# Macaron block: mixture feed-forward, chunked gated delta attention, mixture feed-forward

A Trainium2 kernel in raw Bass, and a series of changes to it. Each change is traced through the code, then its result is given.

The kernel keeps the residual stream in `xres` and runs layer norm, a routed mixture feed-forward, chunked recurrent attention and a second feed-forward, then stores `xres` from the sync queue. Each engine has its own hand-written queue, and counting semaphores are the only order between queues. For the weight matmuls the operands are split into a high and a low part, and `acc3` sums three products of those parts into a PSUM bank. In `feed_forward`, four chunks of 512 tokens each take 13 hidden steps: the tensor queue makes `h` and up products, scalar applies Silu, vector forms `p` and `a`, scalar and gpsimd split `a` into `ahi` and `alo`, and `down` accumulates into `ps[:, 6:8, :]`. Thresholds start from `steps = HT * NCHUNK * f + i * HT`, so one set of semaphores counts through both feed-forwards.

## The inputs

The reference program's inputs, by name, type and shape:

~~~text
L0_attn_hidden_states: float32 [8, 256, 256]
L0_attn_Wq: float32 [256, 192]
L0_attn_Wk: float32 [256, 192]
L0_attn_Wv: float32 [256, 384]
L0_attn_Wa: float32 [256, 6]
L0_attn_Wb: float32 [256, 6]
L0_attn_Wg: float32 [256, 384]
L0_attn_Wo: float32 [384, 256]
L0_attn_conv_wq: float32 [192, 4]
L0_attn_conv_wk: float32 [192, 4]
L0_attn_conv_wv: float32 [384, 4]
L0_attn_A_log: float32 [6]
L0_attn_dt_bias: float32 [6]
L0_attn_norm_weight: float32 [64]
L0_ffn_gate_w: float32 [8, 256]
L0_ffn_w1: float32 [8, 256, 176]
L0_ffn_w2: float32 [8, 176, 256]
L0_ffn_w3: float32 [8, 256, 176]
L0_ffn_sw1: float32 [256, 176]
L0_ffn_sw2: float32 [176, 256]
L0_ffn_sw3: float32 [256, 176]
~~~

## The kernel

This version passes the check below. Parts that the changes do not touch are left out, as marked.

~~~python
from contextlib import ExitStack
import concourse.bass as bass
from concourse import mybir
ALU = mybir.AluOpType
ACT = mybir.ActivationFunctionType
AX_X = mybir.AxisListType.X
F32 = mybir.dt.float32
F32R = mybir.dt.float32r
BF16 = mybir.dt.bfloat16
P = 128
B, T, D = 8, 256, 256
CH = 32
NQ = P // CH
NG = B // NQ
NC = T // CH
NT = NG * NC
KD = D // P
NP = NT // 2
TOK = NT * P
E, HID = 8, 176
HT = (E * HID + HID + P - 1) // P
HF = HT * P
CHUNK = 512
NCHUNK = TOK // CHUNK
TPC = CHUNK // P
H, DK, DV = 6, 32, 64
QK, VD = H * DK, H * DV
FEAT = 2 * QK + VD
FM = FEAT // P
GAB = VD + 2 * H
KO = VD // P
INST = NT * H
IH = INST // 32
TAPS = 4
PAD = TAPS - 1
ROUTE = E + 1
EPS = 1e-5
C_ID, C_TRI, C_STR, C_BLK = 0, P, 2 * P, 3 * P
C_INC = 4 * P
C_NST = C_INC + CH
C_TIE = C_NST + CH
C_SEL = C_TIE + E * E
C_ALL = C_SEL + HF
# ... lines 44 to 60 left out
def macaron(nc, x, wq, wk, wv, wg, wa, wb, wo, cwq, cwk, cwv, a_log, dt_bias, nw, gate_w,
# ... lines 62 to 65 left out
    def at(name, off, shape, dt=F32):
        size = 2 if dt == BF16 else 4
        n = size
        for s in shape[1:]:
            n *= s
        assert off + n <= room, (name, off + n, room)
        return nc.alloc_sbuf_tensor_at(name, shape, dt, offset=base + off)
    def sem(name):
        return ctx.enter_context(nc.semaphore(name))
    KB = 1024
# ... lines 76 to 95 left out
    F = (o + 63) // 64 * 64
# ... lines 97 to 102 left out
    WB = 4 * KD * HF
    W2B = 4 * HT * D
    assert WB == W2B
    ffn = []
    for f in range(2):
# ... lines 108 to 110 left out
        for n, name in enumerate(["w2h", "w2l"]):
            t[name] = at(f"{name}_{f}", F + (4 + n) * WB, [P, HT, D], F32R)
        r = F + 6 * WB
        t["r1"] = at(f"r1_{f}", r, [P, KD, HF])
        t["r3"] = at(f"r3_{f}", r + WB, [P, KD, HF])
        t["r2"] = at(f"r2_{f}", r + 2 * WB, [P, HT, D])
        C4 = 4 * CHUNK
        t["s"] = at(f"s_{f}", r, [P, 2, CHUNK])
# ... lines 119 to 145 left out
    FEND = (r + 63) // 64 * 64
# ... lines 147 to 150 left out
    AEND = o + 4 * KO * D
# ... lines 152 to 158 left out
    BR = o
# ... lines 160 to 171 left out
    SL = 4 * INST * CH
# ... lines 173 to 180 left out
    SB = 4 * NG * VD
# ... lines 182 to 195 left out
    o += 12 * INST
    o = max(o, AEND)
    cw = at("cw", o, [P, FM, TAPS])
    o += 4 * FM * TAPS
# ... lines 200 to 205 left out
    X = at("X", 16 * KB, [P, IH, CH, CH])
    U = at("U", 16 * KB + SL, [P, IH, CH, CH])
    S = at("S", 40 * KB, [P, NG, VD])
    R = at("R", 40 * KB + SB, [P, NG, VD])
# ... lines 210 to 213 left out
    ps = ctx.enter_context(nc.psum_tensor("ps", [P, 8, 512], F32))
    tri_out = nc.dram_tensor("tri_out", [NQ, INST, CH, CH], F32, kind="Internal").ap()
    inv_in = nc.dram_tensor("inv_in", [NQ, INST, CH, CH], F32, kind="Internal").ap()
    names = ("x_in const_in rw1 rw3 rw2 rgate rattn small_in x_out tri_w tri_r inv_w inv_r "
             "const_ok wh_ok wl_ok wgt_hi wgt_lo attn_hi attn_lo wo_sc "
             "ln_var ln_sd xn_ok tr_ok xhi_ok xlo_ok "
             "sc_ok sig_ok scT_ok c3_ok c3T_ok cT_ok "
             "h_ok uc_ok silu_ok p_ok a_ok ahi_ok alo_ok ystep y_ok res_ok "
             "padz cbz pj_ok pj_ev conv_ok tq_ok tq_ev gt_ok gt_ev dch "
             "l2_ss l2_sd z_ok ez_ok w_ok lnw_ok g_ok cum_ok ge_ok rhsd_ok dec_ok beta_ok kb_ok qk_ok "
# ... lines 224 to 226 left out
    def gview(r):
        return r.rearrange("p (c b t) -> p c b t", c=TPC, b=NQ)
    def acc3(pe, dst, lh, ll, rh, rl, start, stop, **kw):
        pe.matmul(dst, ll, rh, start=start, stop=False, **kw)
        pe.matmul(dst, lh, rl, start=False, stop=False, **kw)
        return pe.matmul(dst, lh, rh, start=False, stop=stop, **kw)
    block = ctx.enter_context(nc.Block())
    @block.sync
    def _(sp):
# ... lines 236 to 241 left out
        def load_ffn(f):
            t = ffn[f]
            RT = E * HID
            for k in range(KD):
                sp.dma_start(t["gr"][:, k, :], gate_w[k * P:(k + 1) * P, :]).then_inc(s["rgate"], 16)
            for key, w, sw, sm in (("r1", w1, sw1, "rw1"), ("r3", w3, sw3, "rw3")):
                for k in range(KD):
                    sp.dma_start(t[key][:, k, 0:RT].rearrange("p (e h) -> p e h", e=E),
                                 w[:, k * P:(k + 1) * P, :].rearrange("e p h -> p e h")).then_inc(s[sm], 16)
                    sp.dma_start(t[key][:, k, RT:RT + HID], sw[k * P:(k + 1) * P, :]).then_inc(s[sm], 16)
            n = RT // P
            sp.dma_start(t["r2"][:, 0:n, :],
                         w2.rearrange("e h d -> (e h) d").rearrange("(n p) d -> p n d", p=P)).then_inc(s["rw2"], 16)
            sp.dma_start(t["r2"][:, n, :], sw2[0:P, :]).then_inc(s["rw2"], 16)
            sp.wait_ge(s["padz"], 3 * (f + 1))
            sp.dma_start(t["r2"][0:HID - P, n + 1, :], sw2[P:HID, :]).then_inc(s["rw2"], 16)
# ... lines 258 to 268 left out
        for w, rows in ((cwq, QK), (cwk, QK), (cwv, VD)):
            done = 0
            while done < rows:
                m, p0 = divmod(row, P)
                n = min(P - p0, rows - done)
                sp.dma_start(cw[p0:p0 + n, m, :], w[done:done + n, :]).then_inc(s["small_in"], 16)
                done += n
                row += n
        sp.dma_start(alog[:, :], a_log).then_inc(s["small_in"], 16)
        sp.dma_start(dtb[:, :], dt_bias).then_inc(s["small_in"], 16)
        for r in range(P // DV):
            sp.dma_start(nwt[r * DV:(r + 1) * DV, :], nw).then_inc(s["small_in"], 16)
        sp.wait_ge(s["gm_ev"], INST // 8)
        for q in range(NQ):
            sp.dma_start(tri_out[q].rearrange("n s t -> s n t"),
                         ltn[CH * q:CH * q + CH, :, :]).then_inc(s["tri_w"], 16)
        sp.wait_ge(s["tri_w"], 16 * NQ)
        sp.dma_start(X[:, :, :, :].rearrange("p h s t -> p (h s t)"),
                     tri_out.rearrange("q (n h) s t -> (q n) (h s t)", h=IH)).then_inc(s["tri_r"], 16)
        sp.wait_ge(s["inv_ok"], 1)
        sp.dma_start(inv_in.rearrange("q (n h) s t -> (q n) (h s t)", h=IH),
                     U[:, :, :, :].rearrange("p h s t -> p (h s t)")).then_inc(s["inv_w"], 16)
        sp.wait_ge(s["inv_w"], 16)
        for q in range(NQ):
            sp.dma_start(tt[CH * q:CH * q + CH, :, :],
                         inv_in[q].rearrange("n s t -> s n t")).then_inc(s["inv_r"], 16)
        sp.wait_ge(s["o_ok"], NC)
        sp.wait_ge(s["S_ok"], NC - 1)
        sp.wait_ge(s["wo_ev"], NT)
        load_ffn(1)
        sp.dma_start(ffn[1]["sT"][:, 0:HF], consts[:, C_SEL:C_ALL]).then_inc(s["const_in"], 16)
        sp.wait_ge(s["res_ok"], 2 * NCHUNK)
        for b in range(B):
            g, q = divmod(b, NQ)
            sp.dma_start(out[b].rearrange("(c t) d -> t c d", t=CH),
                         xres[CH * q:CH * q + CH, g * NC:(g + 1) * NC, :]).then_inc(s["x_out"], 16)
        sp.wait_ge(s["x_out"], 16 * B)
    @block.tensor
    def _(pe):
        def layernorm(ph):
            if ph == 0:
                pe.wait_ge(s["const_in"], 32)
            for n in range(NT):
                m = n // 2
                pe.wait_ge(s["xn_ok"], NT * ph + n + 1)
                if n % 2 == 0 and m >= 4:
                    pe.wait_ge(s["xlo_ok"], NP * ph + m - 3)
                for k in range(KD):
                    mm = pe.transpose(ps[:, m % 4, k * 2 * P + (n % 2) * P:k * 2 * P + (n % 2) * P + P],
                                      xn[:, n % 4, k * P:(k + 1) * P], ident[:, C_ID:C_ID + P])
                mm.then_inc(s["tr_ok"], 1)
        def route(f):
            t = ffn[f]
            ph = 2 * f
            pe.wait_ge(s["xlo_ok"], NP * (ph + 1))
            pe.wait_ge(s["wgt_lo"], f + 1)
            for i in range(NCHUNK):
                for k in range(KD):
                    c = slice(i * CHUNK, (i + 1) * CHUNK)
                    mm = acc3(pe, ps[0:E, i, :], t["gh"][:, k, :], t["gl"][:, k, :], xhi[:, k, c], xlo[:, k, c],
                              k == 0, k == KD - 1)
                mm.then_inc(s["sc_ok"], 1)
            pe.wait_ge(s["sig_ok"], NCHUNK * (f + 1))
            for n in range(NT):
                mm = pe.transpose(ps[:, 4, n * E:(n + 1) * E], t["sT"][0:E, n * P:(n + 1) * P],
                                  ident[0:E, C_ID:C_ID + E])
            mm.then_inc(s["scT_ok"], 1)
            pe.wait_ge(s["c3_ok"], f + 1)
            half = NT // 2
            for n in range(NT):
                v = ps[0:3 * ROUTE, 5 + n // half, :].bitcast(BF16)
                mm = pe.transpose(v[:, (n % half) * P:(n % half + 1) * P], t["c3"][:, n, :], identb[:, :])
            mm.then_inc(s["c3T_ok"], 1)
            pe.wait_ge(s["cT_ok"], 2 * (f + 1))
            pe.wait_ge(s["wl_ok"], 3 * (f + 1))
        def feed_forward(f):
            t = ffn[f]
            route(f)
            with pe.Fori(0, NCHUNK) as i:
                c = bass.ds(i * CHUNK, CHUNK)
                steps = HT * NCHUNK * f + i * HT
                def down(j):
                    pe.wait_ge(s["alo_ok"], steps + j + 1)
                    if j == 0:
                        pe.wait_ge(s["res_ok"], i + NCHUNK * f)
                    for q in range(TPC):
                        dst = ps[:, 6 + q // 2, (q % 2) * D:(q % 2 + 1) * D]
                        tok = slice(q * P, (q + 1) * P)
                        mm = acc3(pe, dst, t["ahi"][:, j % 3, tok], t["alo"][:, j % 3, tok],
                                  t["w2h"][:, j, :], t["w2l"][:, j, :],
                                  j == 0 and q % 2 == 0, j == HT - 1, skip_group_check=True)
                    mm.then_inc(s["ystep"], 1)
                for j in range(HT):
                    hid = slice(j * P, (j + 1) * P)
                    pe.wait_ge(s["silu_ok"], steps + max(j - 1, 0))
                    for k in range(KD):
                        mm = acc3(pe, ps[:, j % 2, :], t["w1h"][:, k, hid], t["w1l"][:, k, hid],
                                  xhi[:, k, c], xlo[:, k, c], k == 0, k == KD - 1)
                    mm.then_inc(s["h_ok"], 1)
                    pe.wait_ge(s["a_ok"], steps + max(j - 1, 0))
                    for k in range(KD):
                        acc3(pe, ps[:, 2 + j % 2, :], t["w3h"][:, k, hid], t["w3l"][:, k, hid],
                             xhi[:, k, c], xlo[:, k, c], k == 0, k == KD - 1)
                    pe.matmul(ps[:, 4 + j % 2, :], t["sel"][0:3 * ROUTE, hid], t["cT"][0:3 * ROUTE, c],
                              start=True, stop=True).then_inc(s["uc_ok"], 1)
                    if j >= 2:
                        down(j - 2)
                down(HT - 2)
                down(HT - 1)
        def project():
            pe.wait_ge(s["xlo_ok"], 2 * NP)
            pe.wait_ge(s["attn_lo"], 2)
            def features(m):
                for ch in range(NCHUNK):
                    n = m * NCHUNK + ch
                    if n >= 4:
                        pe.wait_ge(s["pj_ev"], n - 3)
                    c = slice(ch * CHUNK, (ch + 1) * CHUNK)
                    f = slice(m * P, (m + 1) * P)
                    for k in range(KD):
                        mm = acc3(pe, ps[:, n % 4, :], wqkvh[:, k, f], wqkvl[:, k, f], xhi[:, k, c], xlo[:, k, c],
                                  k == 0, k == KD - 1)
                    mm.then_inc(s["pj_ok"], 1)
            def turn(m):
                pe.wait_ge(s["conv_ok"], m + 1)
                for r in range(4):
                    if m > 0:
                        pe.wait_ge(s["tq_ev"], 4 * (m - 1) + r + 1)
                    for i in range(4):
                        g, c = divmod(4 * r + i, NC)
                        mm = pe.transpose(ps[:, 4 + r, i * P:(i + 1) * P],
                                          y[:, g, c, :, :].rearrange("p b t -> p (b t)"),
                                          ident[:, C_ID:C_ID + P])
                    mm.then_inc(s["tq_ok"], 1)
            features(0)
            features(1)
            for m in range(FM):
                turn(m)
                if m + 2 < FM:
                    features(m + 2)
            for n in range(NT):
                pe.wait_ge(s["pj_ev"], FM * NCHUNK)
                if n >= 4:
                    pe.wait_ge(s["gt_ev"], n - 3)
                c = slice(n * P, (n + 1) * P)
                for k in range(KD):
                    mm = acc3(pe, ps[:, n % 4, 0:GAB], xhi[:, k, c], xlo[:, k, c], wgabh[:, k, :], wgabl[:, k, :],
                              k == 0, k == KD - 1)
                mm.then_inc(s["gt_ok"], 1)
# ... lines 418 to 430 left out
        def grams():
# ... lines 432 to 435 left out
            for i in range(INST):
                n, h = divmod(i, H)
                bank = (i // 8) % 8
                if i % 8 == 0 and i >= 64:
                    pe.wait_ge(s["gm_ev"], i // 8 - 7)
                f = slice(h * DK, (h + 1) * DK)
# ... lines 442 to 447 left out
        def chunk_steps():
# ... lines 449 to 452 left out
            def each():
                for g in range(NG):
                    for h in range(H):
                        for q in range(NQ):
                            yield g, h, slice(CH * q, CH * q + CH), slice(h * DV, (h + 1) * DV)
            for c in range(NC):
# ... lines 459 to 483 left out
                for g, h, r, v in each():
                    mm = pe.matmul(ps[r, 4 + g, v], dec[r, (g * NC + c) * H + h, :], dlt[r, g, v],
                                   start=(c == 0 and h == 0), stop=True, skip_group_check=True)
                mm.then_inc(s["o_ok"], 1)
        def output():
            pe.wait_ge(s["wo_sc"], 3)
            pe.wait_ge(s["dlt_ok"], NC)
            for i in range(NT + 1):
                if i < NT:
                    c, g = divmod(i, NG)
                    n = g * NC + c
                    if g == 0:
                        pe.wait_ge(s["on_ok"], c + 1)
                    if i >= 2:
                        pe.wait_ge(s["ol_ok"], i - 1)
                    for k in range(KO):
                        mm = pe.transpose(ps[:, i % 2, k * P:(k + 1) * P],
                                          qkv[:, n, 2 * QK + k * P:2 * QK + (k + 1) * P], ident[:, C_ID:C_ID + P])
                    mm.then_inc(s["ot_ok"], 1)
                if i >= 1:
                    j = i - 1
                    pe.wait_ge(s["ol_ok"], j + 1)
                    if j >= 2:
                        pe.wait_ge(s["wo_ev"], j - 1)
                    for k in range(KO):
                        mm = acc3(pe, ps[:, 2 + j % 2, 0:D], oh[:, j % 2, k, :], ol[:, j % 2, k, :],
                                  woh[:, k, :], wol[:, k, :], k == 0, k == KO - 1)
                    mm.then_inc(s["wo_ok"], 1)
        layernorm(0)
        feed_forward(0)
        layernorm(1)
        project()
        decays()
        grams()
        chunk_steps()
        output()
        layernorm(2)
        feed_forward(1)
    @block.scalar
    def _(act):
        def layernorm(ph):
            act.wait_ge(s["ln_var"], ph + 1)
            act.activation(stdev[:, :], vareps[:, :], ACT.Sqrt).then_inc(s["ln_sd"], 1)
            for m in range(NP):
                act.wait_ge(s["tr_ok"], NT * ph + 2 * m + 2)
                act.copy(xhi[:, :, m * 2 * P:(m + 1) * 2 * P],
                         ps[:, m % 4, :].rearrange("p (k t) -> p k t", k=KD)).then_inc(s["xhi_ok"], 1)
        def split_weights(f):
            t = ffn[f]
            act.wait_ge(s["rgate"], 32 * (f + 1))
            if f == 1:
                act.wait_ge(s["wo_ev"], NT)
            act.copy(t["gh"][:, :, :], t["gr"][:, :, :]).then_inc(s["wgt_hi"], 1)
            act.wait_ge(s["padz"], 3 * (f + 1))
            act.wait_ge(s["rw1"], 64 * (f + 1))
            act.copy(t["w1h"][:, :, :], t["r1"][:, :, :]).then_inc(s["wh_ok"], 1)
            act.wait_ge(s["rw3"], 64 * (f + 1))
            act.copy(t["w3h"][:, :, :], t["r3"][:, :, :]).then_inc(s["wh_ok"], 1)
            act.wait_ge(s["rw2"], 48 * (f + 1))
            act.copy(t["w2h"][:, :, :], t["r2"][:, :, :]).then_inc(s["wh_ok"], 1)
        def feed_forward(f):
            t = ffn[f]
            for i in range(NCHUNK):
                act.wait_ge(s["sc_ok"], NCHUNK * f + i + 1)
                if i == 0:
                    act.wait_ge(s["const_ok"], 2 + f)
                act.activation(t["sT"][0:E, i * CHUNK:(i + 1) * CHUNK], ps[0:E, i, :],
                               ACT.Sigmoid).then_inc(s["sig_ok"], 1)
            act.wait_ge(s["cT_ok"], 2 * (f + 1))
            with act.Fori(0, NCHUNK) as i:
                steps = HT * NCHUNK * f + i * HT
                def high(j):
                    act.wait_ge(s["a_ok"], steps + j + 1)
                    act.wait_ge(s["ystep"], steps + max(j - 2, 0))
                    act.copy(t["ahi"][:, j % 3, :], t["a"][:, j % 2, :]).then_inc(s["ahi_ok"], 1)
                for j in range(HT):
                    act.wait_ge(s["h_ok"], steps + j + 1)
                    act.wait_ge(s["p_ok"], steps + max(j - 1, 0))
                    act.activation(t["s"][:, j % 2, :], ps[:, j % 2, :], ACT.Silu).then_inc(s["silu_ok"], 1)
                    if j >= 1:
                        high(j - 1)
                high(HT - 1)
        def project():
            act.wait_ge(s["rattn"], 16 * 13)
            act.wait_ge(s["res_ok"], NCHUNK)
            act.copy(wqkvh[:, :, :], wqkv_r[:, :, :]).then_inc(s["attn_hi"], 1)
            act.copy(wgabh[:, :, :], wgab_r[:, :, :]).then_inc(s["attn_hi"], 1)
            act.wait_ge(s["wo_sc"], 1)
            act.copy(woh[:, :, :], wo_r[:, :, :]).then_inc(s["wo_sc"], 1)
        def convolve():
            act.wait_ge(s["small_in"], 16 * 11)
            act.wait_ge(s["cbz"], 1)
            def silu_turned(m):
                for r in range(4):
                    act.wait_ge(s["tq_ok"], 4 * m + r + 1)
                    act.activation(qkv[:, 4 * r:4 * r + 4, m * P:(m + 1) * P],
                                   ps[:, 4 + r, :].rearrange("p (n f) -> p n f", n=4),
                                   ACT.Silu).then_inc(s["tq_ev"], 1)
            for m in range(FM):
                for ch in range(NCHUNK):
                    n = m * NCHUNK + ch
                    g, half = divmod(ch, 2)
                    act.wait_ge(s["pj_ok"], n + 1)
                    if m >= 2:
                        act.wait_ge(s["conv_ok"], m - 1)
                    t0 = PAD + half * TPC * CH
                    act.copy(cb[:, m % 2, g * NQ:(g + 1) * NQ, t0:t0 + TPC * CH].rearrange(
                        "p b (c t) -> p c b t", c=TPC), gview(ps[:, n % 4, :])).then_inc(s["pj_ev"], 1)
                if m >= 1:
                    silu_turned(m - 1)
            silu_turned(FM - 1)
            for n in range(NT):
                act.wait_ge(s["gt_ok"], n + 1)
                act.activation(silug[:, n, :], ps[:, n % 4, 0:VD], ACT.Silu)
                act.copy(ab[:, n, :], ps[:, n % 4, VD:GAB]).then_inc(s["gt_ev"], 1)
# ... lines 599 to 617 left out
        def chunk_steps():
            for c in range(NC):
                act.wait_ge(s["d_ok"], c + 1)
                if c > 0:
                    act.wait_ge(s["o_ok"], c)
                act.copy(dlt[:, :, :], ps[:, 2:4, 0:VD]).then_inc(s["dlt_ok"], 1)
                act.wait_ge(s["o_ok"], c + 1)
                act.wait_ge(s["R_ok"], c + 1)
                for g in range(NG):
                    e = act.copy(qkv[:, g * NC + c, 2 * QK:FEAT], ps[:, 4 + g, 0:VD])
                e.then_inc(s["o_ev"], 1)
                act.wait_ge(s["ost_ok"], c + 1)
                act.activation(small["ostd"][:, :, :].rearrange("p n h -> p (n h)")[:, c * NG * H:(c + 1) * NG * H],
                               small["orms"][:, :, :].rearrange("p n h -> p (n h)")[:, c * NG * H:(c + 1) * NG * H],
                               ACT.Sqrt).then_inc(s["osd_ok"], 1)
        def output():
            for i in range(NT):
                act.wait_ge(s["ot_ok"], i + 1)
                if i >= 2:
                    act.wait_ge(s["wo_ok"], i - 1)
                act.copy(oh[:, i % 2, :, :].rearrange("p k t -> p (k t)"),
                         ps[:, i % 2, 0:KO * P]).then_inc(s["oh_ok"], 1)
        split_weights(0)
        layernorm(0)
        feed_forward(0)
        project()
        layernorm(1)
        convolve()
        gates()
        chunk_steps()
        output()
        layernorm(2)
        split_weights(1)
        feed_forward(1)
    @block.gpsimd
    def _(pool):
        def split_weights(f):
            t = ffn[f]
            RT = (E + 1) * HID
            if f == 1:
                pool.wait_ge(s["wo_ev"], NT)
            pool.memset(t["r1"][:, :, RT:HF], 0.0).then_inc(s["padz"], 1)
            pool.memset(t["r3"][:, :, RT:HF], 0.0).then_inc(s["padz"], 1)
            pool.memset(t["r2"][:, HT - 1, :], 0.0).then_inc(s["padz"], 1)
            pool.wait_ge(s["rgate"], 32 * (f + 1))
            pool.wait_ge(s["wgt_hi"], f + 1)
            pool.tensor_tensor(t["gl"][:, :, :], t["gr"][:, :, :], t["gh"][:, :, :].bitcast(F32),
                               ALU.subtract).then_inc(s["wgt_lo"], 1)
            for r, (raw, hi, lo) in enumerate((("r1", "w1h", "w1l"), ("r3", "w3h", "w3l"), ("r2", "w2h", "w2l"))):
                pool.wait_ge(s["wh_ok"], 3 * f + r + 1)
                pool.tensor_tensor(t[lo][:, :, :], t[raw][:, :, :], t[hi][:, :, :].bitcast(F32),
                                   ALU.subtract).then_inc(s["wl_ok"], 1)
        def feed_forward(f):
            t = ffn[f]
            pool.wait_ge(s["cT_ok"], 2 * (f + 1))
            with pool.Fori(0, NCHUNK) as i:
                steps = HT * NCHUNK * f + i * HT
                for j in range(HT):
                    pool.wait_ge(s["ahi_ok"], steps + j + 1)
                    pool.tensor_tensor(t["alo"][:, j % 3, :], t["a"][:, j % 2, :],
                                       t["ahi"][:, j % 3, :].bitcast(F32), ALU.subtract).then_inc(s["alo_ok"], 1)
        def attention():
            pool.wait_ge(s["res_ok"], NCHUNK)
            pool.memset(cb[:, :, :, 0:PAD], 0.0).then_inc(s["cbz"], 1)
            pool.wait_ge(s["attn_hi"], 2)
            pool.tensor_tensor(wqkvl[:, :, :], wqkv_r[:, :, :], wqkvh[:, :, :].bitcast(F32),
                               ALU.subtract).then_inc(s["attn_lo"], 1)
            pool.tensor_tensor(wgabl[:, :, :], wgab_r[:, :, :], wgabh[:, :, :].bitcast(F32),
                               ALU.subtract).then_inc(s["attn_lo"], 1)
            pool.wait_ge(s["wo_sc"], 2)
            pool.tensor_tensor(wol[:, :, :], wo_r[:, :, :], woh[:, :, :].bitcast(F32),
                               ALU.subtract).then_inc(s["wo_sc"], 1)
            pool.wait_ge(s["g_ok"], 1)
            pool.wait_ge(s["tq_ev"], 4 * FM)
            gall = small["g"][:, :, :].rearrange("p n h -> p (n h)")
            pool.tensor_tensor(rhsd[:, :, :], gall.unsqueeze(2).broadcast_to((P, INST, CH)),
                               incl.unsqueeze(1).broadcast_to((P, INST, CH)), ALU.mult).then_inc(s["rhsd_ok"], 1)
            pool.wait_ge(s["beta_ok"], 1)
            pool.wait_ge(s["qk_ok"], 1)
            pool.tensor_tensor(kb[:, :, :].rearrange("p n (h d) -> p n h d", h=H),
                               qkv[:, :, QK:2 * QK].rearrange("p n (h d) -> p n h d", h=H),
                               small["beta"][:, :, :].unsqueeze(3).broadcast_to((P, NT, H, DK)),
                               ALU.mult).then_inc(s["kb_ok"], 1)
            pool.wait_ge(s["cum_ok"], 1 + INST * CH // 512)
            pool.wait_ge(s["dec_ok"], INST * CH // 512)
            pool.tensor_tensor(ltn[:, :, :], dec[:, :, :], nstrict.unsqueeze(1).broadcast_to((P, INST, CH)),
                               ALU.mult).then_inc(s["mask_ok"], 1)
            pool.wait_ge(s["mask_ok"], 1)
            pool.tensor_tensor(dec[:, :, :], dec[:, :, :], incl.unsqueeze(1).broadcast_to((P, INST, CH)),
                               ALU.mult).then_inc(s["mask_ok"], 1)
            pool.wait_ge(s["kT_ok"], 1)
            pool.wait_ge(s["kb_ok"], 1)
            pool.wait_ge(s["ge_ok"], 1)
            kv = qkv[:, :, QK:2 * QK].rearrange("p n (h d) -> p n h d", h=H)
            pool.tensor_tensor(kv, kv, ge[:, 1, :].rearrange("p (n h) -> p n h", h=H).unsqueeze(3).broadcast_to(
                (P, NT, H, DK)), ALU.mult).then_inc(s["kE_ok"], 1)
            vv = qkv[:, :, 2 * QK:FEAT].rearrange("p n (h d) -> p n h d", h=H)
            pool.tensor_tensor(vv, vv, small["beta"][:, :, :].unsqueeze(3).broadcast_to((P, NT, H, DV)),
                               ALU.mult).then_inc(s["kE_ok"], 1)
            pool.wait_ge(s["gm_ok"], INST // 8)
            pool.memset(U[:, :, :, :], 0.0).then_inc(s["u_init"], 1)
            pool.wait_ge(s["u_init"], 1)
            pool.memset(U[:, :, :, :].rearrange("p h s t -> p h (s t)")[:, :, 0:CH * CH:CH + 1],
                        1.0).then_inc(s["u_init"], 1)
        split_weights(0)
        feed_forward(0)
        attention()
        split_weights(1)
        feed_forward(1)
    @block.vector
    def _(v):
        chain = [0]
        def link(ins):
            chain[0] += 1
            ins.then_inc(s["dch"], 1)
            v.wait_ge(s["dch"], chain[0])
        def layernorm(ph):
            if ph == 0:
                v.wait_ge(s["x_in"], 16 * B)
            for n in range(NT):
                e = v.bn_stats(stats[:, n, :], xres[:, n, :])
            link(e)
            for n in range(NT):
                e = v.bn_aggr(moments[:, n, :], stats[:, n, :])
            link(e)
            v.tensor_scalar(vareps[:, :], moments[:, :, 1], EPS, None, ALU.add).then_inc(s["ln_var"], 1)
            v.wait_ge(s["ln_sd"], ph + 1)
            link(v.reciprocal(rstd[:, :], stdev[:, :]))
            def normal(n):
                if n >= 4:
                    v.wait_ge(s["tr_ok"], NT * ph + n - 3)
                v.tensor_scalar(xn[:, n % 4, :], xres[:, n, :], moments[:, n, 0:1], rstd[:, n:n + 1],
                                ALU.subtract, ALU.mult).then_inc(s["xn_ok"], 1)
            for n in range(4):
                normal(n)
            for m in range(NP):
                v.wait_ge(s["xhi_ok"], NP * ph + m + 1)
                c = slice(m * 2 * P, (m + 1) * 2 * P)
                v.tensor_tensor(xlo[:, :, c], ps[:, m % 4, :].rearrange("p (k t) -> p k t", k=KD),
                                xhi[:, :, c].bitcast(F32), ALU.subtract).then_inc(s["xlo_ok"], 1)
                for n in (2 * m + 4, 2 * m + 5):
                    if n < NT:
                        normal(n)
# ... lines 761 to 783 left out
                e = v.tensor_copy(part, t["c9"][:, :, :])
                if r < 2:
                    link(e)
                    link(v.tensor_tensor(t["c9"][:, :, :], t["c9"][:, :, :], part, ALU.subtract))
            e.then_inc(s["c3_ok"], 1)
            v.wait_ge(s["c3T_ok"], f + 1)
            for r in range(2):
                v.tensor_copy(t["cT"][0:3 * ROUTE, r * TOK // 2:(r + 1) * TOK // 2],
                              ps[0:3 * ROUTE, 5 + r, :].bitcast(BF16)).then_inc(s["cT_ok"], 1)
        def feed_forward(f):
            t = ffn[f]
            if f == 0:
                v.wait_ge(s["const_in"], 32)
                v.tensor_copy(identb[:, :], ident[:, C_ID:C_ID + P]).then_inc(s["const_ok"], 1)
                v.tensor_copy(t["sel"][0:3 * ROUTE, :], t["sT"][0:3 * ROUTE, 0:HF]).then_inc(s["const_ok"], 1)
            else:
                v.wait_ge(s["const_in"], 48)
                v.tensor_copy(t["sel"][0:3 * ROUTE, :], t["sT"][0:3 * ROUTE, 0:HF]).then_inc(s["const_ok"], 1)
            route(f)
            with v.Fori(0, NCHUNK) as i:
                steps = HT * NCHUNK * f + i * HT
                for j in range(HT):
                    v.wait_ge(s["silu_ok"], steps + j + 1)
                    v.wait_ge(s["uc_ok"], steps + j + 1)
                    v.wait_ge(s["a_ok"], steps + max(j - 1, 0))
                    v.tensor_tensor(t["p"][:, j % 2, :], t["s"][:, j % 2, :], ps[:, 2 + j % 2, :],
                                    ALU.mult).then_inc(s["p_ok"], 1)
                    v.wait_ge(s["p_ok"], steps + j + 1)
                    v.wait_ge(s["alo_ok"], steps + max(j - 1, 0))
                    v.tensor_tensor(t["a"][:, j % 2, :], t["p"][:, j % 2, :], ps[:, 4 + j % 2, :],
                                    ALU.mult).then_inc(s["a_ok"], 1)
                v.wait_ge(s["ystep"], steps + HT)
                xr = xres[:, bass.ds(i * TPC, TPC), :]
                v.tensor_tensor(xr, xr, ps[:, 6:8, :].rearrange("p b (q d) -> p (b q) d", d=D),
                                ALU.add).then_inc(s["res_ok"], 1)
        def convolve():
            for m in range(FM):
                v.wait_ge(s["pj_ev"], (m + 1) * NCHUNK)
                v.wait_ge(s["cbz"], 1)
                if m > 0:
                    v.wait_ge(s["conv_ok"], m)
                link(v.tensor_scalar(ysum[:, :, :], cb[:, m % 2, :, PAD:PAD + T], cw[:, m, PAD:PAD + 1], None,
                                     ALU.mult))
                for i in range(1, PAD):
                    link(v.scalar_tensor_tensor(out=ysum[:, :, :], in0=cb[:, m % 2, :, i:i + T],
                                                scalar=cw[:, m, i:i + 1], in1=ysum[:, :, :],
                                                op0=ALU.mult, op1=ALU.add))
                if m > 0:
                    v.wait_ge(s["tq_ok"], 4 * m)
                for b in range(B):
                    g, q = divmod(b, NQ)
                    e = v.scalar_tensor_tensor(out=y[:, g, :, q, :],
                                               in0=cb[:, m % 2, b, 0:T].rearrange("p (c t) -> p c t", t=CH),
                                               scalar=cw[:, m, 0:1],
                                               in1=ysum[:, b, :].rearrange("p (c t) -> p c t", t=CH),
                                               op0=ALU.mult, op1=ALU.add)
                e.then_inc(s["conv_ok"], 1)
        def gates():
# ... lines 842 to 848 left out
            v.scalar_tensor_tensor(out=m_["az"][:, :, :], in0=m_["z"][:, :, :], scalar=-1.0, in1=m_["z"][:, :, :],
                                   op0=ALU.mult, op1=ALU.max).then_inc(s["z_ok"], 1)
            v.tensor_reduce(ss_qk[:, :, :], sq[:, :, :].rearrange("p n (h d) -> p n h d", d=DK), AX_X,
                            ALU.add).then_inc(s["l2_ss"], 1)
# ... lines 853 to 867 left out
            link(v.scalar_tensor_tensor(out=m_["sp"][:, :, :], in0=m_["z"][:, :, :], scalar=0.0,
                                        in1=m_["lnw"][:, :, :], op0=ALU.max, op1=ALU.add))
            v.scalar_tensor_tensor(out=m_["g"][:, :, :], in0=m_["sp"][:, :, :], scalar=-1.0,
                                   in1=alog[:, :].unsqueeze(1).broadcast_to((P, NT, H)),
# ... lines 872 to 939 left out
                std = small["ostd"][:, :, :].rearrange("p n h -> p (n h)")[:, cs]
                link(v.tensor_reduce(rms, osq[:, :, :].rearrange("p g (h d) -> p (g h) d", h=H), AX_X, ALU.add))
                v.tensor_scalar(rms, rms, 1.0 / DV, EPS, ALU.mult, ALU.add).then_inc(s["ost_ok"], 1)
                v.wait_ge(s["osd_ok"], c + 1)
                link(v.reciprocal(std, std))
                r4 = std.rearrange("p (g h) -> p g h", g=NG).unsqueeze(3).broadcast_to((P, NG, H, DV))
                link(v.tensor_tensor(ov4, ov4, r4, ALU.mult))
                v.tensor_tensor(ov, ov, silug[:, c:NT:NC, :], ALU.mult).then_inc(s["on_ok"], 1)
        def output():
            for i in range(NT + 1):
                if i < NT:
                    v.wait_ge(s["oh_ok"], i + 1)
                    v.tensor_tensor(ol[:, i % 2, :, :].rearrange("p k t -> p (k t)"), ps[:, i % 2, 0:KO * P],
                                    oh[:, i % 2, :, :].rearrange("p k t -> p (k t)").bitcast(F32),
                                    ALU.subtract).then_inc(s["ol_ok"], 1)
                if i >= 1:
                    c, g = divmod(i - 1, NG)
                    n = g * NC + c
                    v.wait_ge(s["wo_ok"], i)
                    v.tensor_tensor(xres[:, n, :], xres[:, n, :], ps[:, 2 + (i - 1) % 2, 0:D],
                                    ALU.add).then_inc(s["wo_ev"], 1)
            v.wait_ge(s["wo_ev"], NT)
        layernorm(0)
        feed_forward(0)
        v.wait_ge(s["res_ok"], NCHUNK)
        v.wait_ge(s["small_in"], 16 * 11)
        v.wait_ge(s["rattn"], 16 * 13)
        v.tensor_scalar(wo_r[:, :, :], wo_r[:, :, :], nwt[:, 0:1], None, ALU.mult).then_inc(s["wo_sc"], 1)
        layernorm(1)
        convolve()
        gates()
        triangles()
        chunk_steps()
        output()
        layernorm(2)
        feed_forward(1)
    ctx.close()
_INS = ["hidden_states", "Wq", "Wk", "Wv", "Wg", "Wa", "Wb", "Wo", "conv_wq", "conv_wk", "conv_wv",
        "A_log", "dt_bias", "norm_weight"]
_FFN = ["gate_w", "w1", "w2", "w3", "sw1", "sw2", "sw3"]
def kernel(**inputs):
    import numpy as _np
    import concourse.bacc as _bacc
    from concourse import mybir as _mybir
    from concourse.bass_utils import run_bass_kernel_spmd as _run
    nc = _bacc.Bacc("TRN2", target_bir_lowering=False, num_devices=1)
    arrays, args = {}, []
    for name in [f"L0_attn_{n}" for n in _INS] + [f"L0_ffn_{n}" for n in _FFN] + ["constants"]:
# ... lines 988 to 996 left out
        args.append(nc.dram_tensor(f"in_{name}_dram", a.shape, _mybir.dt.from_np(a.dtype), kind="ExternalInput").ap())
    args.append(nc.dram_tensor("out_0_dram", (B, T, D), _mybir.dt.float32, kind="ExternalOutput").ap())
# ... lines 999 to 1002 left out
~~~

## The check

Each version is built for the chip and then run in the instruction-level simulator with its race detector on. The run must end, and the outputs must be finite and agree with the reference within bounds. A version can fail by a data race (a PSUM bank conflict among them), a semaphore race, a deadlock, NaN or inf, wrong values, a read of memory that it has not written, or a refusal by the build. The simulator fills memory that was never written with NaN and refuses most reads of bytes that still belong to an earlier tile.

## Change 1, to the kernel above

~~~diff
--- before.py
+++ after.py
@@ -297,7 +297,7 @@
         sp.wait_ge(s["wo_ev"], NT)
         load_ffn(1)
         sp.dma_start(ffn[1]["sT"][:, 0:HF], consts[:, C_SEL:C_ALL]).then_inc(s["const_in"], 16)
-        sp.wait_ge(s["res_ok"], 2 * NCHUNK)
+        sp.wait_ge(s["res_ok"], 1 + 2 * NCHUNK)
         for b in range(B):
             g, q = divmod(b, NQ)
             sp.dma_start(out[b].rearrange("(c t) d -> t c d", t=CH),
@@ -348,9 +348,9 @@
                 c = bass.ds(i * CHUNK, CHUNK)
                 steps = HT * NCHUNK * f + i * HT
                 def down(j):
-                    pe.wait_ge(s["alo_ok"], steps + j + 1)
+                    pe.wait_ge(s["alo_ok"], steps + j + 2)
                     if j == 0:
-                        pe.wait_ge(s["res_ok"], i + NCHUNK * f)
+                        pe.wait_ge(s["res_ok"], 1 + i + NCHUNK * f)
                     for q in range(TPC):
                         dst = ps[:, 6 + q // 2, (q % 2) * D:(q % 2 + 1) * D]
                         tok = slice(q * P, (q + 1) * P)
@@ -360,12 +360,12 @@
                     mm.then_inc(s["ystep"], 1)
                 for j in range(HT):
                     hid = slice(j * P, (j + 1) * P)
-                    pe.wait_ge(s["silu_ok"], steps + max(j - 1, 0))
+                    pe.wait_ge(s["silu_ok"], 1 + steps + max(j - 1, 0))
                     for k in range(KD):
                         mm = acc3(pe, ps[:, j % 2, :], t["w1h"][:, k, hid], t["w1l"][:, k, hid],
                                   xhi[:, k, c], xlo[:, k, c], k == 0, k == KD - 1)
                     mm.then_inc(s["h_ok"], 1)
-                    pe.wait_ge(s["a_ok"], steps + max(j - 1, 0))
+                    pe.wait_ge(s["a_ok"], 1 + steps + max(j - 1, 0))
                     for k in range(KD):
                         acc3(pe, ps[:, 2 + j % 2, :], t["w3h"][:, k, hid], t["w3l"][:, k, hid],
                              xhi[:, k, c], xlo[:, k, c], k == 0, k == KD - 1)
@@ -509,6 +509,7 @@
                         mm = acc3(pe, ps[:, 2 + j % 2, 0:D], oh[:, j % 2, k, :], ol[:, j % 2, k, :],
                                   woh[:, k, :], wol[:, k, :], k == 0, k == KO - 1)
                     mm.then_inc(s["wo_ok"], 1)
+        pe.sem_inc(s["ystep"], 1)
         layernorm(0)
         feed_forward(0)
         layernorm(1)
@@ -553,19 +554,19 @@
             with act.Fori(0, NCHUNK) as i:
                 steps = HT * NCHUNK * f + i * HT
                 def high(j):
-                    act.wait_ge(s["a_ok"], steps + j + 1)
-                    act.wait_ge(s["ystep"], steps + max(j - 2, 0))
+                    act.wait_ge(s["a_ok"], steps + j + 2)
+                    act.wait_ge(s["ystep"], 1 + steps + max(j - 2, 0))
                     act.copy(t["ahi"][:, j % 3, :], t["a"][:, j % 2, :]).then_inc(s["ahi_ok"], 1)
                 for j in range(HT):
                     act.wait_ge(s["h_ok"], steps + j + 1)
-                    act.wait_ge(s["p_ok"], steps + max(j - 1, 0))
+                    act.wait_ge(s["p_ok"], 1 + steps + max(j - 1, 0))
                     act.activation(t["s"][:, j % 2, :], ps[:, j % 2, :], ACT.Silu).then_inc(s["silu_ok"], 1)
                     if j >= 1:
                         high(j - 1)
                 high(HT - 1)
         def project():
             act.wait_ge(s["rattn"], 16 * 13)
-            act.wait_ge(s["res_ok"], NCHUNK)
+            act.wait_ge(s["res_ok"], 1 + NCHUNK)
             act.copy(wqkvh[:, :, :], wqkv_r[:, :, :]).then_inc(s["attn_hi"], 1)
             act.copy(wgabh[:, :, :], wgab_r[:, :, :]).then_inc(s["attn_hi"], 1)
             act.wait_ge(s["wo_sc"], 1)
@@ -637,6 +638,7 @@
                     act.wait_ge(s["wo_ok"], i - 1)
                 act.copy(oh[:, i % 2, :, :].rearrange("p k t -> p (k t)"),
                          ps[:, i % 2, 0:KO * P]).then_inc(s["oh_ok"], 1)
+        act.sem_inc(s["silu_ok"], 1)
         split_weights(0)
         layernorm(0)
         feed_forward(0)
@@ -677,7 +679,7 @@
                     pool.tensor_tensor(t["alo"][:, j % 3, :], t["a"][:, j % 2, :],
                                        t["ahi"][:, j % 3, :].bitcast(F32), ALU.subtract).then_inc(s["alo_ok"], 1)
         def attention():
-            pool.wait_ge(s["res_ok"], NCHUNK)
+            pool.wait_ge(s["res_ok"], 1 + NCHUNK)
             pool.memset(cb[:, :, :, 0:PAD], 0.0).then_inc(s["cbz"], 1)
             pool.wait_ge(s["attn_hi"], 2)
             pool.tensor_tensor(wqkvl[:, :, :], wqkv_r[:, :, :], wqkvh[:, :, :].bitcast(F32),
@@ -719,6 +721,7 @@
             pool.wait_ge(s["u_init"], 1)
             pool.memset(U[:, :, :, :].rearrange("p h s t -> p h (s t)")[:, :, 0:CH * CH:CH + 1],
                         1.0).then_inc(s["u_init"], 1)
+        pool.sem_inc(s["alo_ok"], 1)
         split_weights(0)
         feed_forward(0)
         attention()
@@ -803,16 +806,16 @@
             with v.Fori(0, NCHUNK) as i:
                 steps = HT * NCHUNK * f + i * HT
                 for j in range(HT):
-                    v.wait_ge(s["silu_ok"], steps + j + 1)
+                    v.wait_ge(s["silu_ok"], steps + j + 2)
                     v.wait_ge(s["uc_ok"], steps + j + 1)
-                    v.wait_ge(s["a_ok"], steps + max(j - 1, 0))
+                    v.wait_ge(s["a_ok"], 1 + steps + max(j - 1, 0))
                     v.tensor_tensor(t["p"][:, j % 2, :], t["s"][:, j % 2, :], ps[:, 2 + j % 2, :],
                                     ALU.mult).then_inc(s["p_ok"], 1)
-                    v.wait_ge(s["p_ok"], steps + j + 1)
-                    v.wait_ge(s["alo_ok"], steps + max(j - 1, 0))
+                    v.wait_ge(s["p_ok"], steps + j + 2)
+                    v.wait_ge(s["alo_ok"], 1 + steps + max(j - 1, 0))
                     v.tensor_tensor(t["a"][:, j % 2, :], t["p"][:, j % 2, :], ps[:, 4 + j % 2, :],
                                     ALU.mult).then_inc(s["a_ok"], 1)
-                v.wait_ge(s["ystep"], steps + HT)
+                v.wait_ge(s["ystep"], 1 + steps + HT)
                 xr = xres[:, bass.ds(i * TPC, TPC), :]
                 v.tensor_tensor(xr, xr, ps[:, 6:8, :].rearrange("p b (q d) -> p (b q) d", d=D),
                                 ALU.add).then_inc(s["res_ok"], 1)
@@ -959,9 +962,11 @@
                     v.tensor_tensor(xres[:, n, :], xres[:, n, :], ps[:, 2 + (i - 1) % 2, 0:D],
                                     ALU.add).then_inc(s["wo_ev"], 1)
             v.wait_ge(s["wo_ev"], NT)
+        for n in ("p_ok", "a_ok", "res_ok"):
+            v.sem_inc(s[n], 1)
         layernorm(0)
         feed_forward(0)
-        v.wait_ge(s["res_ok"], NCHUNK)
+        v.wait_ge(s["res_ok"], 1 + NCHUNK)
         v.wait_ge(s["small_in"], 16 * 11)
         v.wait_ge(s["rattn"], 16 * 13)
         v.tensor_scalar(wo_r[:, :, :], wo_r[:, :, :], nwt[:, 0:1], None, ALU.mult).then_inc(s["wo_sc"], 1)
~~~

Each of `ystep`, `silu_ok`, `alo_ok`, `p_ok`, `a_ok` and `res_ok` receives one increment at its queue's start, and the printed waits on them rise by one. Two things are to be checked: whether every wait on these six semaphores demands the same completed instructions as before, and whether each added `sem_inc` sits on the only engine that increments that semaphore, ahead of its other increments.

Take the waits one semaphore at a time. `alo_ok` is now `steps + j + 2` in `down` and `1 + steps + max(j - 1, 0)` on vector. `silu_ok`, `a_ok` and `p_ok` move to the same two forms. `ystep` becomes `1 + steps + max(j - 2, 0)` in `high` and `1 + steps + HT` before the add. `res_ok` is `1 + i + NCHUNK * f` in `down`, 5 in `project`, in `attention` and in the vector body, and 9 on sync. Each old threshold N is now N + 1, and one unit at most comes from a `sem_inc`, so N completed instructions are still required.

The increments sit where the counts are made: `ystep` on tensor, `silu_ok` on scalar, `alo_ok` on gpsimd, and `p_ok`, `a_ok`, `res_ok` on vector. Each precedes every wait of its queue, so it always executes. Waits that used to ask for 0, such as `silu_ok` before step 0, ask for 1 and are paid by that unit. Both places hold, and nothing new can block.

Verdict: it passes the check.

Result: the version passed the check.

## Change 2, to the kernel above

~~~diff
--- before.py
+++ after.py
@@ -571,7 +571,7 @@
             act.wait_ge(s["wo_sc"], 1)
             act.copy(woh[:, :, :], wo_r[:, :, :]).then_inc(s["wo_sc"], 1)
         def convolve():
-            act.wait_ge(s["small_in"], 16 * 11)
+            act.wait_ge(s["small_in"], 16 * 9)
             act.wait_ge(s["cbz"], 1)
             def silu_turned(m):
                 for r in range(4):
~~~

In `convolve` on the scalar queue, the wait on `small_in` is lowered from eleven transfers to nine. Two things are to be checked: whether the `alog` and `dtb` loads have landed before any later scalar instruction reads them, and whether the wait on `wo_sc` in `project` places the scalar queue after the vector queue's wait for all eleven `small_in` transfers.

The `small_in` loads are issued in this order: the convolution rows take 2 + 2 + 3 transfers into `cw`, then come `alog` and `dtb` as numbers eight and nine, then two copies of `nw` into `nwt`, eleven in all. They share one semaphore. The Trainium skill's DMA page says that counts from a later transfer can fill the total, so 144 alone does not prove that the first nine have landed. The lowered wait therefore does not by itself cover `alog` and `dtb`; an earlier wait on the queue has to.

That wait is in `project`, which the scalar queue runs before `layernorm(1)` and `convolve`: `act.wait_ge(s["wo_sc"], 1)`. Three instructions increment `wo_sc`. The `woh` copy is behind this very wait, and gpsimd's `wol` subtraction waits for 2, so the first count must be the vector scaling of `wo_r`. It follows `v.wait_ge(s["small_in"], 16 * 11)`, which is all 176 counts. Every scalar instruction after `project` thus runs with all eleven loads landed, and both places hold.

Verdict: it passes the check.

Result: the version passed the check.

## Change 3, to the kernel above

~~~diff
--- before.py
+++ after.py
@@ -719,6 +719,7 @@
             pool.wait_ge(s["u_init"], 1)
             pool.memset(U[:, :, :, :].rearrange("p h s t -> p h (s t)")[:, :, 0:CH * CH:CH + 1],
                         1.0).then_inc(s["u_init"], 1)
+        pool.sem_inc(s["alo_ok"], 1)
         split_weights(0)
         feed_forward(0)
         attention()
~~~

The gpsimd queue increments `alo_ok` once before `split_weights(0)`, and every wait on `alo_ok` keeps its threshold. Two things are to be checked: whether the subtraction that writes `alo` for step `j` has finished before `down(j)` reads it, and whether gpsimd has finished reading slot `j % 2` of `a` before the vector queue rewrites that slot.

In `down(j)` the tensor queue waits for `alo_ok` at `steps + j + 1`. Gpsimd's subtraction waits for `ahi_ok`, so this one wait used to cover both `ahi` and `alo`. In chunk 0 `down(0)` asks for 1, which the `sem_inc` supplies alone; its `res_ok` wait asks for 0. Before it, at `j == 2`, the tensor queue has waited for `silu_ok` at 1 and `a_ok` at 1. The scalar queue runs Silu 0, Silu 1, then `high(0)`, and `high(0)` is released by that same first `a_ok`. Nothing orders its write of `ahi` slot 0 before the matmuls of `down(0)` that read it: a race. `alo` slot 0 is read too early as well, but its write comes after the `ahi` copy in the chain.

The vector queue rewrites `a` slot 0 at `j == 2` after `alo_ok` at 1, again the free unit, so gpsimd's read of that slot is unguarded too. That rewrite must first form `p` for step 2 from the products that `down(0)` directly follows, and `down(0)` has nothing more to wait for, so it can start before the rewrite.

Verdict: it fails with a data race.

Result: the version failed with a data race.

~~~text
RaceCondition: Single-core race (core 0)
READ(ahi_0_72) without proper synchronization with prior op WRITE(ahi_0_72) which is Activation instruction #20, but this READ is only synchronized with Activation instructions through #18.
Prior Instruction I-4335 : ACT TensorCopy wait:S[ystep]>=R[Activation_tmp_4321] out=[dt.float32r@ahi_0_72_set:[[1536, 128], [1, 512]]] in=[dt.float32@a_0_71_set:[[1024, 128], [1, 512]]]  update:S[ahi_ok]++1
Current Instruction I-459 :  PE Matmult out=[dt.float32@ps_set+3072:[[4096, 128], [1, 256]]] in=[dt.float32r@w2l_0_65_set:[[3328, 128], [1, 256]], dt.float32r@ahi_0_72_set:[[1536, 128], [1, 128]]] start_tensor_calc=False stop_tensor_calc=False tile_size=(128, 128) tile_position=(0, 0) 
~~~

## Change 4, to the kernel above

~~~diff
--- before.py
+++ after.py
@@ -509,6 +509,7 @@
                         mm = acc3(pe, ps[:, 2 + j % 2, 0:D], oh[:, j % 2, k, :], ol[:, j % 2, k, :],
                                   woh[:, k, :], wol[:, k, :], k == 0, k == KO - 1)
                     mm.then_inc(s["wo_ok"], 1)
+        pe.sem_inc(s["ystep"], 1)
         layernorm(0)
         feed_forward(0)
         layernorm(1)
~~~

The tensor queue increments `ystep` once before `layernorm(0)`, and every wait on `ystep` keeps its threshold. Two things are to be checked: whether `down(j - 3)` has finished reading its slot of `ahi` before `high(j)` overwrites it, and whether the chunk's last `down` has finished writing `ps[:, 6:8, :]` before the vector queue adds those banks into `xres`.

`high(3)` overwrites `ahi` slot 0, which `down(0)` reads, and its `ystep` threshold of 1 is now met by the `sem_inc`. It also waits for `a_ok` at 4. The fourth `a` needs `uc_ok` at 4, and on the tensor queue the products of step 3 stand behind `down(0)`. The Trainium skill's TensorE page has matmuls complete in program order, so `down(0)` is finished. For steps 0 to 2 of a later chunk the up products stand behind the previous chunk's last `down` in the same way. This place holds.

The add waits for `ystep` at `steps + HT`, which is 13 in chunk 0. With one free unit, 12 completed `down` calls suffice, `down(0)` to `down(11)`. `down(HT - 1)` waits only for `alo_ok` at 13, which needs the last `a` and not the add. Once `down(11)` is done, the vector queue reads `ps[:, 6:8, :]` while the tensor queue writes banks 6 and 7 for step 12. The PSUM page calls this a bank collision, and the sum also lacks step 12.

Verdict: it fails with a data race.

Result: the version failed with a data race.

~~~text
PsumBankConflict: PSUM bank conflict (core 0): PE WRITE(ps) and the earlier DVE READ(ps) both use PSUM bank 6, partitions 0-31, and nothing orders them: the earlier instruction is DVE instruction #108 and engine PE is only synchronized with DVE instructions through #107. Two engines may not access one 2048-byte PSUM bank within the same 32-partition quadrant at the same time, reads included and whether or not their bytes overlap (here partitions 0-127 on DVE and 0-127 on PE): the bank is one single-ported RAM per partition and the hardware does not arbitrate. On trn2 the NEFF runs to completion and NRT reports TRAINIUM_NC_ERROR_TYPE_PSUM_COLLISION (NRT_EXEC_COMPLETED_WITH_ERR, code 1004), a colliding read can return corrupted data and a colliding Activation or DVE write is mostly dropped; measured for every pairing of a PE write, an Activation read or write and a DVE read or write in one block, clean across quadrants and across banks. Order the two with a semaphore wait, or put them on different banks. (neuron-cc's scheduler fences such pairs, in a pass concourse does not run; Tile serializes the accesses to each PSUM bank.)
[cut]
~~~

## Change 5, on top of change 1

~~~diff
--- before.py
+++ after.py
@@ -297,7 +297,7 @@
         sp.wait_ge(s["wo_ev"], NT)
         load_ffn(1)
         sp.dma_start(ffn[1]["sT"][:, 0:HF], consts[:, C_SEL:C_ALL]).then_inc(s["const_in"], 16)
-        sp.wait_ge(s["res_ok"], 1 + 2 * NCHUNK)
+        sp.wait_ge(s["res_ok"], 2 * NCHUNK)
         for b in range(B):
             g, q = divmod(b, NQ)
             sp.dma_start(out[b].rearrange("(c t) d -> t c d", t=CH),
~~~

The sync queue's final wait on `res_ok` returns to `2 * NCHUNK`, while the initial increment of `res_ok` stays. Two things are to be checked: whether the last chunk's add into `xres` has finished before the DMAs to `out` read those rows, and whether the sync queue's earlier waits, on `o_ok`, `S_ok` and `wo_ev`, together with this one cover every other write to `xres`.

`res_ok` gets one unit from the vector queue's `sem_inc` and one from each chunk's add: four in `feed_forward(0)` and four in `feed_forward(1)`, nine in all. A threshold of `2 * NCHUNK` is 8, reached after seven adds. The missing one is the second feed-forward's chunk 3, which rewrites `xres[:, 12:16, :]`. The stores for batches 0 to 3 read tiles 0 to 7, which chunks 0 and 1 have finished. The store for batch 4 has `g = 1`, `q = 0` and reads tiles 8 to 15 on partitions 0 to 31. Nothing makes it wait for the last add, and nothing makes that add wait for the store. The DMA read and the vector write of tiles 12 to 15 race, and stale rows can reach `out`.

The earlier waits do cover the other writers. `wo_ev` at 16 accounts for all sixteen attention adds into `xres`, which follow the first feed-forward's four on the vector queue; `o_ok` and `S_ok` concern the recurrence. Of all writes to `xres`, only that last chunk add is left open.

Verdict: it fails with a data race.

Result: the version failed with a data race.

~~~text
RaceCondition: Single-core race (core 0)
WRITE(xres_49) without proper synchronization with prior op READ(xres_49) that updates x_out to 80, but this WRITE only waited on x_out >= 0. The prior op is SDMA packets on HWDGE queue of SP (qSPDynamicHW) engines 0,1,2,3,4,5,6,7,8,9,10,11,12,13,14,15 (#75 on engine 0).
Prior Instruction I-260 :  SP DMACopy out=[dt.float32@out_0_dram_set+262144:[[256, 32], [8192, 8], [1, 256]]] in=[dt.float32@xres_49_set+2048:[[4096, 32], [256, 8], [1, 256]]] queue=qSPDynamicHW mode=Copy oob_is_err=True cce_op=AluOpType.bypass single_packet=False ant_dge_precooked=True  update:S[x_out]+=16
[cut]
~~~

## Change 6, to the kernel above

~~~diff
--- before.py
+++ after.py
@@ -637,6 +637,7 @@
                     act.wait_ge(s["wo_ok"], i - 1)
                 act.copy(oh[:, i % 2, :, :].rearrange("p k t -> p (k t)"),
                          ps[:, i % 2, 0:KO * P]).then_inc(s["oh_ok"], 1)
+        act.sem_inc(s["silu_ok"], 1)
         split_weights(0)
         layernorm(0)
         feed_forward(0)
@@ -677,7 +678,7 @@
                     pool.tensor_tensor(t["alo"][:, j % 3, :], t["a"][:, j % 2, :],
                                        t["ahi"][:, j % 3, :].bitcast(F32), ALU.subtract).then_inc(s["alo_ok"], 1)
         def attention():
-            pool.wait_ge(s["res_ok"], NCHUNK)
+            pool.wait_ge(s["res_ok"], 1 + NCHUNK)
             pool.memset(cb[:, :, :, 0:PAD], 0.0).then_inc(s["cbz"], 1)
             pool.wait_ge(s["attn_hi"], 2)
             pool.tensor_tensor(wqkvl[:, :, :], wqkv_r[:, :, :], wqkvh[:, :, :].bitcast(F32),
~~~

The scalar queue increments `silu_ok` once at its start, and gpsimd's `attention` now waits for `res_ok` to reach `1 + NCHUNK`. Two things are to be checked: whether `res_ok` can reach that value without anything that `attention` itself must first produce, and whether each Silu has finished with `s` and its `ps` bank when the vector and tensor queues pass their `silu_ok` waits.

Only the vector add at the end of each chunk increments `res_ok`, and no initial unit is given to it here. `feed_forward(0)` ends with 4, while `attention` waits for 5. The fifth add belongs to `feed_forward(1)`, behind `convolve` on the vector queue. `convolve` waits for `cbz` at 1, which is the memset right behind gpsimd's wait. Gpsimd waits for vector and vector for gpsimd, so this place is a deadlock. It can only be reached after all four chunks of `feed_forward(0)`.

The other place breaks in chunk 0. At `j == 2` the tensor queue waits for `silu_ok` at 1 and rewrites `ps[:, 0, :]`, the bank that Silu 0 reads. The `sem_inc` alone meets that threshold, and the 26 matmuls in front wait for no scalar instruction of the loop, so the write and the Silu's read of bank 0 are unordered: a PSUM conflict. The vector product for step 0 may likewise read `s` before Silu 0 writes it, because its `uc_ok` wait proves no scalar instruction of the loop; that is a second race.

Verdict: it fails with a data race.

Result: the version failed with a data race.

~~~text
PsumBankConflict: PSUM bank conflict (core 0): PE WRITE(ps) and the earlier Activation READ(ps) both use PSUM bank 0, partitions 0-31, and nothing orders them: the earlier instruction is Activation instruction #18 and engine PE is only synchronized with Activation instructions through #17. Two engines may not access one 2048-byte PSUM bank within the same 32-partition quadrant at the same time, reads included and whether or not their bytes overlap (here partitions 0-127 on Activation and 0-127 on PE): the bank is one single-ported RAM per partition and the hardware does not arbitrate. On trn2 the NEFF runs to completion and NRT reports TRAINIUM_NC_ERROR_TYPE_PSUM_COLLISION (NRT_EXEC_COMPLETED_WITH_ERR, code 1004), a colliding read can return corrupted data and a colliding Activation or DVE write is mostly dropped; measured for every pairing of a PE write, an Activation read or write and a DVE read or write in one block, clean across quadrants and across banks. Order the two with a semaphore wait, or put them on different banks. (neuron-cc's scheduler fences such pairs, in a pass concourse does not run; Tile serializes the accesses to each PSUM bank.)
[cut]
~~~
